# A change to a kernel

A Trainium2 kernel in raw Bass. Each change is traced through the code before it is run; then its result is given, and at the end why.

## The inputs

From the reference program:

~~~python
kernel_name = 'mk_metaformer_d2_conv_nchw128_r4_ab1854'
~~~

The reference program's inputs, by name, type and shape:

~~~text
x: float32 [2, 32, 64, 64]
L0_conv_e0b0c1: float32 [32, 32, 3, 3]
L0_conv_e0b0c2: float32 [32, 32, 3, 3]
L0_conv_e0b1c1: float32 [32, 32, 3, 3]
L0_conv_e0b1c2: float32 [32, 32, 3, 3]
L0_conv_e1b0c1: float32 [32, 32, 3, 3]
L0_conv_e1b0c2: float32 [32, 32, 3, 3]
L0_conv_e1b0ds: float32 [32, 32, 1, 1]
L0_conv_e1b1c1: float32 [32, 32, 3, 3]
L0_conv_e1b1c2: float32 [32, 32, 3, 3]
L0_conv_e2b0c1: float32 [32, 32, 3, 3]
L0_conv_e2b0c2: float32 [32, 32, 3, 3]
L0_conv_e2b0ds: float32 [32, 32, 1, 1]
L0_conv_e2b1c1: float32 [32, 32, 3, 3]
L0_conv_e2b1c2: float32 [32, 32, 3, 3]
L0_conv_dec0w: float32 [32, 32, 2, 2]
L0_conv_dec1w: float32 [32, 32, 2, 2]
L0_ffn_gate_w: float32 [16, 32]
L0_ffn_gate_b: float32 [16]
L0_ffn_weight1: float32 [16, 33, 128]
L0_ffn_weight2: float32 [16, 129, 32]
L1_conv_Wv: float32 [32, 32]
L1_conv_bv: float32 [32]
L1_conv_Wom: float32 [32, 108]
L1_conv_bom: float32 [108]
L1_conv_Wo: float32 [32, 32]
L1_conv_gamma: float32 [32]
L1_conv_beta: float32 [32]
L1_conv_Wc: float32 [32, 32]
L1_ffn_gate_w: float32 [16, 32]
L1_ffn_gate_b: float32 [16]
L1_ffn_weight1: float32 [16, 33, 128]
L1_ffn_weight2: float32 [16, 129, 32]
~~~

## The kernel

This version passes the check below. Parts that the changes do not touch are left out, as marked.

~~~python
import itertools
from contextlib import ExitStack
import numpy as np
import concourse.bass as bass
from concourse import mybir
F32 = mybir.dt.float32
I32 = mybir.dt.int32
ALU = mybir.AluOpType
ACT = mybir.ActivationFunctionType
AX_X = mybir.AxisListType.X
NI, C, HW = 2, 32, 64
R = 4
NY = HW // R
COLS = NI * NY * HW
BANK = 512
NQ = COLS // BANK
EXP, TOPK, HID = 16, 8, 128
TOK = 1024
LOW = -3.0e38
FAR = -1.0e30
G, K, CG = 4, 9, 8
TAPS = K * R * HW
XC, NXC, X0 = 10, 13, -65
NYP, YS0 = 64, -64
XP = XC // 2
TRI = 3 * R * HW
PROWS = 2 * NYP + HW
PCOLS = XC * NXC + HW
WB = HW + XC - 1
PLANE = PROWS * CG * PCOLS
TAPS_FULL = (9, 1, 4)
TAPS_TWO = (6, 2, 2)
LEAD = 2
ZERO = NI * G * PLANE // (128 * 4)
BN_S = float(1.0 / np.sqrt(1.0 + 0.001))
S1 = ["e0b0c1", "e0b0c2", "e0b1c1", "e0b1c2", "e1b0c2", "e1b1c1", "e1b1c2", "e2b0c2", "e2b1c1", "e2b1c2"]
S2 = ["e1b0c1", "e2b0c1"]
DS = ["e1b0ds", "e2b0ds"]
DEC = ["dec0w", "dec1w"]
RAW3 = (len(S1) + len(S2)) * 288
RAWN = RAW3 + 2 * 32 + 2 * 128
def columns(*sizes):
    at, out = 0, {}
    for name, n in sizes:
        out[name] = (at, at + n)
        at += n
    return out, at
CONST, NCONST = columns(
    ("ident", 128), ("chan_mean", 128), ("row_mean", 128), ("same_expert", 128), ("to_expert", 32),
    ("from_expert", 128), ("quarter", 4), ("parity", 2), ("rowsel", 4), ("colsel", 4), ("half", 4),
    ("eps6", 1), ("eps5", 1), ("tapoff", 1), ("ytab", 2 * NYP), ("xtab", XC * NXC),
    ("yabove", 2 * NYP), ("ybelow", 2 * NYP), ("xabove", XP * NXC), ("xbelow", XP * NXC), ("taprow", 3),
    ("fromend", XP * NXC), ("fromstart", XP * NXC), ("notx", 1), ("noty", 1),
    ("xlow", NXC), ("xhigh", NXC))
def constants():
    t = np.zeros((128, NCONST), np.float32)
    def put(name, a):
        lo, hi = CONST[name]
        t[:a.shape[0], lo:hi] = a
    p = np.arange(128)
    put("ident", np.eye(128))
    put("chan_mean", (p[:, None] // 32 == p[None] // 32) / 32.0)
    put("row_mean", (p[:, None] % 32 == p[None] % 32) / 4.0)
    n, q, e = p // 64, p // 16 % 4, p % 16
    same = (n[:, None] == n[None]) & (e[:, None] == e[None])
    put("same_expert", same)
    m = np.arange(32)
    put("to_expert", (n[:, None] == m[None] // 16) & (e[:, None] == m[None] % 16))
    put("from_expert", (m[:, None] // 16 == n[None]) & (m[:, None] % 16 == e[None]))
    put("quarter", q[:, None] == np.arange(4)[None])
    put("parity", q[:, None] % 2 == np.arange(2)[None])
    put("rowsel", p[:, None] // 32 == np.arange(4)[None])
    put("colsel", p[:, None] // 8 % 4 == np.arange(4)[None])
    put("half", np.tile(np.eye(2).reshape(1, 4), (128, 1)))
    put("eps6", np.full((128, 1), 1e-6))
    put("eps5", np.full((128, 1), 1e-5))
    j = np.arange(108) % 27
    k = j % 9
    put("tapoff", np.where(j < 9, k % 3 - 1, np.where(j < 18, k // 3 - 1, 0))[:, None])
    ys = YS0 + np.arange(2 * NYP)
    xs = X0 + np.arange(XC * NXC)
    put("ytab", np.tile(-ys, (128, 1)))
    put("xtab", np.tile(-xs, (128, 1)))
    sp, xp = np.concatenate([ys[0::2], ys[1::2]]), xs[::2]
    put("yabove", np.tile(-sp - 1, (9, 1)))
    put("ybelow", np.tile(sp - 1, (9, 1)))
    put("xabove", np.tile(-xp - 2, (9, 1)))
    put("xbelow", np.tile(xp - 1, (9, 1)))
# ... lines 89 to 92 left out
    put("fromend", np.tile(XP - np.arange(XP * NXC) % XP, (128, 1)))
    put("fromstart", np.tile(np.arange(XP * NXC) % XP + 1, (128, 1)))
    put("xlow", np.tile(-(xs[::XC] + XC), (128, 1)))
    put("xhigh", np.tile(xs[::XC] - 1, (128, 1)))
    return t
def metaformer_kernel(nc, x, convw, gate_w, gate_b, w1, w2, w2b, wv, bv, wom, bom, wo, gamma, beta,
                      wct, consts, out, taps=None):
    with ExitStack() as ctx:
        def sb(name, shape, dt=F32):
            return ctx.enter_context(nc.sbuf_tensor(name, shape, dt))
        def sem(name):
            return ctx.enter_context(nc.semaphore(name))
        planes = nc.dram_tensor("planes", [NI * G * PLANE], F32, kind="Internal").ap()
        om_dram = nc.dram_tensor("om_dram", [108, NI, NY, R * HW], F32, kind="Internal").ap()
        smp_dram = nc.dram_tensor("smp_dram", [NI * G * NY, R * CG * HW], F32, kind="Internal").ap()
        short_dram = nc.dram_tensor("short_dram", [128, COLS], F32, kind="Internal").ap()
        X = sb("X", [128, COLS])
# ... lines 110 to 121 left out
        def area(at, n):
            return arena[:, at:at + n]
        def const(name, parts=128):
            lo, hi = CONST[name]
            return cst[0:parts, lo:hi]
        ident = const("ident")
        raw1 = area(43360, 96).rearrange("p (w c) -> p w c", w=3)
        Wom_r = area(43456, 108)
        raw = area(0, RAWN)
        Tw = area(3776, 3840)
        Sw = area(7616, 1536)
        Ew = area(9152, 512)
        Dw = area(30736, 1024)
        A = [area(10176 + i * 2376, 2376).rearrange("p (n y x) -> p n y x", n=NI, y=NY + 2) for i in range(3)]
        B = [area(26000 + i * 680, 680).rearrange("p (n y x) -> p n y x", n=NI, y=10) for i in range(3)]
        D = [area(28040 + i * 216, 216).rearrange("p (n y x) -> p n y x", n=NI, y=6) for i in range(3)]
        up = area(28688, 2048)
        XCt = area(19200, COLS)
        SQ = area(21248, COLS)
        U = area(23296, COLS)
        W1s = area(31760, 2048)[0:33, :].rearrange("p (e h) -> p e h", e=EXP)
        W2s = area(33808, 512).rearrange("p (e o) -> p e o", e=EXP)
        W2b = area(34320, 16)[0:32, :]
        gb = area(34336, 1)
        graw = area(34338, 16)
        Gw = area(34354, 256).rearrange("p (r h j) -> p r h j", r=R, h=2)
        Gh = area(34610, 64).rearrange("p (h j) -> p h j", h=2)
        LG = area(34680, 1032)
        LGr = area(35712, 1032)
        Ee = area(36744, 1024)
        E2 = area(37768, 1024)
        Pm = area(38792, 1024)
        XTs = area(39816, 2048).rearrange("p (j m) -> p j m", j=16)
        PTs = area(41864, 1024).rearrange("p (j m) -> p j m", j=8)
        FX = area(42888, 470)
        OMs = area(6912, 8192)[0:108, :].rearrange("p (n y r x) -> p n y r x", n=NI, y=NY, r=R)
        VAL = area(15104, COLS)
        T2 = area(17152, COLS)
        SMP = area(25344, COLS)
        SHT = area(27392, COLS)
# ... lines 162 to 175 left out
        NACT = XP * NXC + 3
# ... lines 177 to 180 left out
        kinds = area(36580, 4)[0:NYP, :].rearrange("p (i h) -> p i h", i=2)
        packed = area(36586, NXC)[0:NYP, :]
        rng_cmp = area(36740, 2 * (NXC + NYP))[0:1, :]
        packed_i = packed_i_sb[:, :]
        zeros = area(36744, ZERO)
        zero_bank = area(43264, BANK)
        psA = ctx.enter_context(nc.psum_tensor("psA", [128, COLS], F32))
        psW = ctx.enter_context(nc.psum_tensor("psW", [128, 2, BANK], F32))
        T0 = ctx.enter_context(nc.psum_tensor("T0", [128, BANK], F32))
        T1 = ctx.enter_context(nc.psum_tensor("T1", [128, BANK], F32))
        x_in, cst_in, raw_in, small_in = sem("x_in"), sem("cst_in"), sem("raw_in"), sem("small_in")
        ffn_in = sem("ffn_in")
        zeroed, planes_zero = sem("zeroed"), sem("planes_zero")
        borders = sem("borders")
        w_zero, w_ready, t_ready = sem("w_zero"), sem("w_ready"), sem("t_ready")
        bd_ready = sem("bd_ready")
        ln_mean, ln_cent, ln_sq, ln_var = sem("ln_mean"), sem("ln_cent"), sem("ln_sq"), sem("ln_var")
        ln_std, ln_rstd, ln_out = sem("ln_std"), sem("ln_rstd"), sem("ln_out")
        conv_sum, evac_act, evac_dve, conv_res = sem("conv_sum"), sem("evac_act"), sem("evac_dve"), sem("conv_res")
        up_sum, up_relu, up_mix = sem("up_sum"), sem("up_relu"), sem("up_mix")
        x_upd = sem("x_upd")
        f_gw, f_xt, f_xts, f_lg, f_lgs = sem("f_gw"), sem("f_xt"), sem("f_xts"), sem("f_lg"), sem("f_lgs")
        f_top, f_ex, f_cand, f_ct, f_pack = sem("f_top"), sem("f_ex"), sem("f_cand"), sem("f_ct"), sem("f_pack")
        f_back, f_msk, f_max, f_rest = sem("f_back"), sem("f_msk"), sem("f_max"), sem("f_rest")
        f_exp, f_exp2, f_den, f_rden, f_dif, f_p = (sem("f_exp"), sem("f_exp2"), sem("f_den"), sem("f_rden"),
                                                    sem("f_dif"), sem("f_p"))
        f_pt, f_pts, f_pool, f_pooled = sem("f_pt"), sem("f_pts"), sem("f_pool"), sem("f_pooled")
        f_h, f_gelu, f_o, f_ob, f_ot, f_obs, f_y = (sem("f_h"), sem("f_gelu"), sem("f_o"), sem("f_ob"),
                                                    sem("f_ot"), sem("f_obs"), sem("f_y"))
        f_one = sem("f_one")
        d_val, d_vals, d_vst, d_om, d_oma, d_omv, d_omst, d_dxy = (
            sem("d_val"), sem("d_vals"), sem("d_vst"), sem("d_om"), sem("d_oma"), sem("d_omv"), sem("d_omst"),
            sem("d_dxy"))
        d_short, d_ext, d_all, d_rng, d_cmp = sem("d_short"), sem("d_ext"), sem("d_all"), sem("d_rng"), sem("d_cmp")
        d_kext, d_tr, d_reach, d_act, d_words, words_in = (sem("d_kext"), sem("d_tr"), sem("d_reach"), sem("d_act"),
                                                           sem("d_words"), sem("words_in"))
        hat_abs, hx_ready, hx_free, ay_ready, ay_free = (
# ... lines 218 to 229 left out
        def bank(t, q):
            return t[:, q * BANK:(q + 1) * BANK]
        def inner(t, n, y0, ny, step=1, dx=0, w=None, r0=0, r1=128):
            w = w or t.shape[3] - 2
            nn = slice(0, NI) if n is None else slice(n, n + 1)
            return t[r0:r1, nn, y0:y0 + (ny - 1) * step + 1:step, dx:dx + (w - 1) * step + 1:step]
        CONVS = [("e0b0c1", A[0], A[1], None, None, 64), ("e0b0c2", A[1], A[2], A[0], None, 64),
# ... lines 237 to 241 left out
        CHUNKS = []
        counts = {"act": 0, "dve": 0}
        FIRST_CHUNK = []
# ... lines 245 to 250 left out
        def chunk_out(eng, j):
            _, _, who, n = CHUNKS[j]
            eng.wait_ge(evac_act if who == "act" else evac_dve, n)
        def source_chunks(i, q):
            if i == 0:
                return None
            n = FIRST_CHUNK[i] - FIRST_CHUNK[i - 1]
            return FIRST_CHUNK[i - 1] + ((1 if q < 2 else 3) if n == NQ and CONVS[i][5] == 64 else n - 1)
        def chunk_view(size, q):
            return (q // 2, q % 2 * 8, 8) if size == 64 else (None, 0, size // R)
        def psum_view(j, size):
            n, y0, ny = chunk_view(size, CHUNKS[j][1])
            cols = (1 if n is not None else NI) * ny * size
            return bank(psA, j % NQ)[:, 0:cols].rearrange(
                "p (n y x) -> p n y x", n=1 if n is not None else NI, y=ny)
        T3 = Tw.rearrange("p (v k m) -> p v k m", v=len(S1), k=3)
# ... lines 267 to 269 left out
        raw3 = raw[:, 0:RAW3].rearrange("p (v k e o) -> p v k e o", v=12, k=3, e=3)
# ... lines 271 to 273 left out
        OM_ACT = 12
        OM_OUT = [("act" if k % 2 == 0 or k >= 8 else "dve", k // 2 + 1 if k < 8 else k - 3) for k in range(R * NQ)]
        def om_bank(k):
            return [psW[:, 0], psW[:, 1], T0, T1][k % 4][0:108, :].rearrange("p (y x) -> p y x", x=HW)
        def om_rows(k):
            q, r = divmod(k, R)
            return OMs[:, q // 2, q % 2 * 8:q % 2 * 8 + 8, r, :]
# ... lines 281 to 303 left out
        def load_ffn(sp, f):
            if f == 1:
                sp.wait_ge(d_smp, 2 * NQ)
            sp.dma_start(W1s, w1[f].rearrange("e d h -> d e h")).then_inc(ffn_in, 16)
            sp.dma_start(W2s, w2[f, :, 0:HID].rearrange("e h o -> h e o")).then_inc(ffn_in, 16)
            sp.dma_start(W2b, w2b[f]).then_inc(ffn_in, 16)
            sp.dma_start(gb, bass.AP(gate_b.tensor, f * EXP, [[0, 8], [1, EXP], [1, 1]])).then_inc(ffn_in, 16)
            for r in range(R):
                sp.dma_start(graw[32 * r:32 * r + 32, :], gate_w[f]).then_inc(ffn_in, 16)
        FFN_IN = 16 * (4 + R)
# ... lines 314 to 325 left out
                def others(iy0):
                    with eng.Fori(iy0, yhi) as iy:
                        body(cx, iy, nch, eng.snap(pairs))
                        eng.reg_add(pairs, pairs, 1)
# ... lines 330 to 339 left out
        def load_word(eng, word_reg, cx, iy):
            eng.reg_load(word_reg, words[0:1, bass.ds(iy * NXC + cx, 1)])
            return eng.snap(word_reg)
        def hold(eng, value, lo, hi):
            reg = eng.alloc_register(f"held{next(held)}")
            eng.reg_mov(reg, value)
            return eng.snap(reg, min_val=lo, max_val=hi)
        held = itertools.count()
        def row_fields(eng, w, h):
            b = 8 * h
            return (hold(eng, (w >> b) & 7, 0, XP - 1), hold(eng, (w >> (b + 3)) & 7, 1, XP),
                    hold(eng, (w >> (b + 6)) & 1, 0, 1), hold(eng, ((w >> (b + 7)) & 1) * TRI, 0, TRI))
        def by_kind(eng, full, run):
            with eng.If(full > 0):
                run(TAPS_FULL)
                eng.nop()
            with eng.If(full < 1):
                run(TAPS_TWO)
                eng.nop()
        def counters(eng, names=("pairs_run", "chunks_run")):
            regs = []
            for name in names:
                reg = eng.alloc_register(name)
                eng.reg_mov(reg, 0)
                regs.append(reg)
            return regs
        @block.sync
        def _(sp):
            sp.dma_start(cst[:, :], consts).then_inc(cst_in, 16)
            for n in range(NI):
                for r in range(R):
                    src = bass.AP(x.tensor, n * C * HW * HW + r * HW, [[HW * HW, C], [R * HW, NY], [1, HW]])
                    sp.dma_start(X[32 * r:32 * r + 32, n * 1024:(n + 1) * 1024].rearrange(
                        "p (y x) -> p y x", x=HW), src).then_inc(x_in, 16)
            for r in range(R):
                rows = slice(32 * r, 32 * r + 32)
# ... lines 376 to 388 left out
            for l in range(2):
# ... lines 390 to 396 left out
                def load_bands(cx, iy, nch, done):
                    for h in range(2):
                        sp.wait_ge(v_free[h], done + 1)
                        for ng in range(NI * G):
                            src = bass.AP(planes.tensor, (iy * 2 + h) * (CG * PCOLS) + cx * XC + ng * PLANE,
                                          [[R * CG * PCOLS, NY], [PCOLS, R * CG], [1, WB]])
                            sp.dma_start(Vt[16 * ng:16 * ng + 16, h], src).then_inc(v_loaded[h], 16)
                walk(sp, pairs, chunks, load_bands)
                sp.wait_ge(d_smp, NQ * (l + 1))
                sp.dma_start(smp_dram, SMP).then_inc(d_smst, 16)
                sp.wait_ge(d_smst, 16 * (l + 1))
                for ng in range(NI * G):
                    n, g = divmod(ng, G)
                    src = bass.AP(smp_dram.tensor, ng * NY * 2048, [[HW, 32], [2048, NY], [1, HW]])
                    sp.dma_start(VAL[32 * g:32 * g + 32, n * 1024:(n + 1) * 1024].rearrange(
                        "p (y x) -> p y x", x=HW), src).then_inc(d_smld, 16)
                if l == 1:
                    sp.dma_start(SHT, short_dram).then_inc(d_shld, 16)
# ... lines 415 to 425 left out
        def _(pool):
            for r in range(R):
                pool.dma_start(raw[32 * r:32 * r + 32, :], convw).then_inc(raw_in, 16)
            pool.memset(Tw, 0.0).then_inc(w_zero, 1)
            pool.memset(area(7616, 2048), 0.0).then_inc(w_zero, 1)
            pool.memset(Dw, 0.0).then_inc(w_zero, 1)
            pool.wait_ge(w_zero, 3)
            pool.wait_ge(raw_in, 16 * R)
            made = [0]
            def copy(dst, src):
                if made[0]:
                    pool.wait_ge(w_ready, made[0])
                pool.tensor_copy(dst, src).then_inc(w_ready, 1)
                made[0] += 1
            for ro in range(R):
# ... lines 441 to 479 left out
                        def run(kind):
                            _, _, fold = kind
                            with pool.Fori(lo, hi):
                                n = pool.snap(shifts)
                                pool.wait_ge(ay_middle, done * 2 + (h + 1))
                                for i in range(2):
                                    pool.wait_ge(p_part, n + (LEAD + i + 1))
                                    pool.wait_ge(p_ready, n + (LEAD + i))
                                    a, b = (Pt[:, i, o * 256:(o + fold) * 256] for o in (0, fold))
                                    pool.tensor_tensor(a, a, b, ALU.add).then_inc(p_ready, 1)
                                pool.reg_add(shifts, shifts, 2)
                        by_kind(pool, full, run)
                walk(pool, pairs, chunks, folds)
            pool.wait_ge(planes_zero, 16)
        W_ALL = 22 + 4 + 2 * R
        def banded_act(act):
            act.wait_ge(w_zero, 1)
            act.wait_ge(raw_in, 16 * R)
            for r in range(R):
                lo, hi = max(r - 1, 0), min(r + 2, R)
                src = raw3[32 * r:32 * r + 32, 0:len(S1), :, lo - r + 1:hi - r + 1, :]
                act.activation(T3[32 * r:32 * r + 32, :, :, 32 * lo:32 * hi].rearrange("p v k m -> p (v k) m"),
                               src.rearrange("p v k e o -> p (v k) (e o)"), ACT.Copy).then_inc(t_ready, 1)
        def ln_pe(pe, i, src, ready):
            for q in range(NQ):
                ready(pe, q)
                pe.matmul(bank(psA, q), const("chan_mean"), bank(src, q), start=True, stop=True)\
                    .then_inc(ln_mean, 1)
            for q in range(NQ):
                pe.wait_ge(ln_sq, NQ * i + q + 1)
                pe.matmul(bank(psA, q), const("chan_mean"), bank(SQ, q), start=True, stop=True)\
                    .then_inc(ln_var, 1)
        def ln_act(act, i, eps):
            for q in range(NQ):
                act.wait_ge(ln_cent, NQ * i + q + 1)
                act.activation(bank(SQ, q), bank(XCt, q), ACT.Square).then_inc(ln_sq, 1)
            for q in range(NQ):
                act.wait_ge(ln_var, NQ * i + q + 1)
                act.activation(bank(SQ, q), bank(psA, q), ACT.Sqrt, bias=const(eps)).then_inc(ln_std, 1)
        def ln_dve(dve, i, src, ready, dst):
            for q in range(NQ):
                ready(dve, q)
                dve.wait_ge(ln_mean, NQ * i + q + 1)
                dve.tensor_tensor(bank(XCt, q), bank(src, q), bank(psA, q), ALU.subtract).then_inc(ln_cent, 1)
            for q in range(NQ):
                dve.wait_ge(ln_std, NQ * i + q + 1)
                dve.reciprocal(bank(SQ, q), bank(SQ, q)).then_inc(ln_rstd, 1)
                dve.wait_ge(ln_rstd, NQ * i + q + 1)
                o, a, b = dst(q), bank(XCt, q), bank(SQ, q)
                if len(o.shape) == 3:
                    a, b = (t.rearrange("p (y x) -> p y x", x=HW) for t in (a, b))
                dve.tensor_tensor(o, a, b, ALU.mult).then_inc(ln_out, 1)
        def x_loaded(eng, q):
            if q == 0:
                eng.wait_ge(x_in, 16 * NI * R)
        def x_updated(stage):
            return lambda eng, q: eng.wait_ge(x_upd, NQ * stage + q + 1)
        def unet_pe(pe):
            pe.wait_ge(t_ready, R)
            pe.wait_ge(raw_in, 16 * R)
            pe.wait_ge(borders, 18)
            for j, (i, q, _, _) in enumerate(CHUNKS):
                name, src, _, _, ds_src, size = CONVS[i]
                if i == 0:
                    pe.wait_ge(ln_out, 2 if q < 2 else 4)
                else:
                    chunk_out(pe, source_chunks(i, q))
# ... lines 547 to 568 left out
                else:
# ... lines 570 to 575 left out
                    for k in range(3):
                        mm = pe.matmul(ps[0:32], raw3[96:128, len(S1) + v, k, 2, :],
                                       inner(src, n, 0, ny, 2, k, size, r0=96), start=False, stop=True,
                                       skip_group_check=True, tile_position=(96, 0))
                mm.then_inc(conv_sum, 1)
            chunk_out(pe, len(CHUNKS) - 1)
            for h in range(2):
                for l in range(2):
                    o = bank(psA, 0).rearrange("p (n y a x b) -> p n y a x b", n=NI, y=4, a=2, b=2)[:, :, :, h, :, l]
                    for n in range(NI):
                        mm = pe.matmul(o[:, n], D3[:, 0, h, l, :], inner(D[2], n, 1, 4, 1, 1)[:, 0],
                                       start=True, stop=True, skip_group_check=True)
            mm.then_inc(up_sum, 1)
            pe.wait_ge(up_mix, 1)
            for q in range(NQ):
                n, half = divmod(q, 2)
                for h in range(2):
                    for l in range(2):
                        o = bank(psA, q).rearrange("p (y a x b) -> p y a x b", y=4, a=2, b=2)[:, :, h, :, l]
                        mm = pe.matmul(o, D3[:, 1, h, l, :], inner(B[0], n, 1 + 4 * half, 4, 1, 1)[:, 0],
                                       start=True, stop=True, skip_group_check=True)
                mm.then_inc(up_sum, 1)
        def unet_act(act):
            for j, (i, q, who, _) in enumerate(CHUNKS):
# ... lines 600 to 606 left out
            act.wait_ge(up_sum, 1)
            act.activation(bank(up, 0), bank(psA, 0), ACT.Relu, scale=BN_S * BN_S).then_inc(up_relu, 1)
            for q in range(NQ):
                act.wait_ge(up_sum, q + 2)
                if q == 0:
                    act.wait_ge(up_mix, 1)
                act.activation(bank(up, q), bank(psA, q), ACT.Relu, scale=BN_S * BN_S).then_inc(up_relu, 1)
        def unet_dve(dve):
            done = 0
            for j, (i, q, who, _) in enumerate(CHUNKS):
                if who != "dve":
                    continue
                _, _, dst, res, _, size = CONVS[i]
                n, y0, ny = chunk_view(size, q)
                o, rr, ps = inner(dst, n, y0 + 1, ny, 1, 1), inner(res, n, y0 + 1, ny, 1, 1), psum_view(j, size)
                dve.wait_ge(conv_sum, j + 1)
                if i == 1:
                    dve.wait_ge(ln_out, NQ)
                if done:
                    dve.wait_ge(evac_dve, done)
                if size < 64:
                    chunk_out(dve, FIRST_CHUNK[i] - 2)
                for m in range(o.shape[1]):
                    ins = dve.scalar_tensor_tensor(out=o[:, m], in0=ps[:, m], scalar=BN_S, in1=rr[:, m],
                                                   op0=ALU.mult, op1=ALU.add)
                ins.then_inc(conv_res, 1)
                done += 1
                dve.wait_ge(conv_res, done)
                dve.tensor_scalar(o, o, 0.0, None, ALU.max).then_inc(evac_dve, 1)
            dve.wait_ge(evac_dve, done)
            dve.wait_ge(up_relu, 1)
            for n in range(NI):
                o = inner(B[0], n, 1, 8, 1, 1)[:, 0]
                ins = dve.scalar_tensor_tensor(
                    out=o, in0=inner(B[2], n, 1, 8, 1, 1)[:, 0], scalar=BN_S,
                    in1=bank(up, 0)[:, n * 256:(n + 1) * 256].rearrange("p (y x) -> p y x", x=32),
                    op0=ALU.mult, op1=ALU.add)
            ins.then_inc(up_mix, 1)
            for q in range(NQ):
                n, half = divmod(q, 2)
                u3 = bank(up, q).rearrange("p (y x) -> p y x", x=HW)
                dve.wait_ge(up_relu, q + 2)
                dve.scalar_tensor_tensor(out=u3, in0=inner(A[0], n, 1 + 8 * half, 8, 1, 1)[:, 0], scalar=BN_S,
                                         in1=u3, op0=ALU.mult, op1=ALU.add).then_inc(up_mix, 1)
                dve.wait_ge(up_mix, q + 2)
                dve.tensor_tensor(bank(X, q), bank(X, q), bank(up, q), ALU.add).then_inc(x_upd, 1)
# ... lines 653 to 668 left out
        OB = FX[:, 396:460].rearrange("p (h o) -> p h o", h=2)
        def ffn_pe(pe, f):
            for j in range(16):
                pe.wait_ge(ln_out, NQ * (1 if f == 0 else 3) + j // 4 + 1)
                mm = pe.transpose(psA[:, 128 * j:128 * j + 128], U[:, 128 * j:128 * j + 128], ident)
                if j % 4 == 3:
                    mm.then_inc(f_xt, 1)
            pe.wait_ge(f_gw, 2 * f + 2)
            for b in range(2):
                for pr in range(4):
                    for r in range(R):
                        for h in range(2):
# ... lines 681 to 683 left out
                            mm = pe.matmul(o, Gw[:, r, h, :],
                                           U[:, at:at + 128].rearrange("p (y x) -> p y x", x=HW),
                                           start=r == 0 and h == 0, stop=r == 3 and h == 1,
                                           skip_group_check=True, tile_position=(0, 32 * pr))
                mm.then_inc(f_lg, 1)
            pe.wait_ge(f_ex, f + 1)
            pe.matmul(T0[0:32, 0:32], const("to_expert"), spread, start=True, stop=True).then_inc(f_cand, 1)
            pe.wait_ge(f_pack, 2 * f + 2)
            pe.matmul(T1[:, 0:33], const("from_expert", 32), pack, start=True, stop=True).then_inc(f_back, 1)
            pe.wait_ge(f_exp, f + 1)
            pe.matmul(T0[:, 0:1], const("same_expert"), esum, start=True, stop=True).then_inc(f_den, 1)
            for j in range(8):
                pe.wait_ge(f_p, 2 * f + j // 4 + 1)
                mm = pe.transpose(psW[:, j // 4, 128 * (j % 4):128 * (j % 4) + 128], Pm[:, 128 * j:128 * j + 128],
                                  ident)
                if j % 4 == 3:
                    mm.then_inc(f_pt, 1)
            pe.wait_ge(f_xts, NQ * (f + 1))
            pe.wait_ge(f_pts, 2 * (f + 1))
            for n in range(NI):
                for quarter in range(4):
                    for b in range(2):
                        for r in range(R):
                            at = n * 64 + quarter * 16
                            mm = pe.matmul(T1[0:32, n * 16:n * 16 + 16],
# ... lines 709 to 711 left out
                                           skip_group_check=True)
            mm.then_inc(f_pool, 1)
            pe.wait_ge(f_pooled, f + 1)
            for e in range(EXP):
                mm = pe.matmul(T0[:, 2 * e:2 * e + 2], W1s[:, e, :], pooled[:, e:e + 17:16], start=True, stop=True,
                               skip_group_check=True)
            mm.then_inc(f_h, 1)
            pe.wait_ge(f_gelu, f + 1)
            for e in range(EXP):
                mm = pe.matmul(T1[0:32, 2 * e:2 * e + 2], W2s[:, e, :], hid[:, 2 * e:2 * e + 2], start=True,
                               stop=True, skip_group_check=True)
            mm.then_inc(f_o, 1)
            pe.wait_ge(f_ob, f + 1)
            pe.transpose(T0[:, 0:32], oexp, ident[0:32, 0:32]).then_inc(f_ot, 1)
            pe.wait_ge(f_obs, f + 1)
            for q in range(NQ):
                for h in range(2):
                    for r in range(R):
                        o = psA[32 * r:32 * r + 32, q * BANK + h * 256:q * BANK + h * 256 + 256]
                        mm = pe.matmul(o.rearrange("p (b t) -> p b t", b=2), OB[32 * q:32 * q + 32, h, :],
                                       Pm[32 * q:32 * q + 32, :].rearrange("p (b r t) -> p b r t", b=2, r=R)[:, :, r],
                                       start=True, stop=True, skip_group_check=True,
                                       tile_position=(32 * q, 32 * r))
                mm.then_inc(f_y, 1)
        def ffn_act(act, f):
            if f == 0:
# ... lines 738 to 742 left out
            act.wait_ge(f_max, f + 1)
            act.activation(Ee, LG[:, 0:TOK], ACT.Exp, bias=nmax, accum_out=esum).then_inc(f_exp, 1)
            act.wait_ge(f_rest, f + 1)
            act.activation(E2, LGr[:, 0:TOK], ACT.Exp, bias=nmax).then_inc(f_exp2, 1)
            for b in range(2):
                act.wait_ge(f_pt, 2 * f + b + 1)
                act.activation(PTs[:, 4 * b:4 * b + 4, :].rearrange("p j m -> p (j m)"), psW[:, b, :], ACT.Copy)\
                    .then_inc(f_pts, 1)
            act.wait_ge(f_h, f + 1)
            act.activation(hid, T0[:, 0:32], ACT.Gelu).then_inc(f_gelu, 1)
        def ffn_dve(dve, f):
            if f == 0:
# ... lines 755 to 767 left out
            for b in range(2):
                dve.wait_ge(f_lg, 2 * f + b + 1)
                dve.tensor_scalar(LG[:, b * BANK:(b + 1) * BANK], psW[:, b, :], gb, None, ALU.add).then_inc(f_lgs, 1)
            dve.wait_ge(f_lgs, 2 * f + 2)
            dve.wait_ge(f_one, 2 * f + 2)
# ... lines 773 to 778 left out
            dve.wait_ge(f_cand, f + 1)
            dve.tensor_copy(cand, T0[0:32, 0:32]).then_inc(f_ct, 1)
            dve.wait_ge(f_ct, 3 * f + 1)
            dve.max(best, cand).then_inc(f_ct, 1)
# ... lines 783 to 787 left out
            dve.wait_ge(f_back, f + 1)
            dve.tensor_scalar(nmax, T1[:, 32:33], -1.0, None, ALU.mult).then_inc(f_max, 1)
            dve.tensor_tensor(picked.rearrange("p (q j) -> p q j", q=4),
                              T1[:, 0:32].rearrange("p (q j) -> p q j", q=4),
# ... lines 792 to 802 left out
            dve.wait_ge(f_den, f + 1)
            dve.reciprocal(rden, T0[:, 0:1]).then_inc(f_rden, 1)
            dve.wait_ge(f_exp2, f + 1)
            for b in range(2):
# ... lines 807 to 878 left out
            def add_values(n, i):
                pe.wait_ge(m_ready, n + (LEAD + i + 1))
                for q in range(NQ):
                    mm = pe.matmul(bank(psA, q), ident, bank(Mt[:, i % 2], q), start=False, stop=True,
                                   skip_group_check=True)
                mm.then_inc(acc_sum, 1)
# ... lines 885 to 888 left out
                    def run(kind):
                        _, _, left = kind
                        with pe.Fori(lo, hi):
                            n = pe.snap(shifts)
                            for i in range(2):
                                pe.wait_ge(p_ready, n + (LEAD + i + 1))
                                for k in range(left):
                                    mm = pe.matmul(psW[:, i, 0:256], ident, Pt[:, i, k * 256:(k + 1) * 256],
                                                   start=k == 0, stop=k == left - 1, skip_group_check=True)
                                mm.then_inc(w_sum, 1)
                                add_values(n, i - 1)
                            pe.reg_add(shifts, shifts, 2)
# ... lines 901 to 916 left out
        def dcn_act(act, l, pairs, chunks, abses, start_pair, word_reg):
# ... lines 918 to 933 left out
            def hat(dst, src, shift, done):
                act.activation(dst, src, ACT.Abs, bias=shift).then_inc(hat_abs, 1)
                act.wait_ge(hat_abs, act.snap(abses) + 1)
                act.reg_add(abses, abses, 1)
                act.activation(dst, dst, ACT.Relu, bias=1.0, scale=-1.0).then_inc(done, 1)
            def row_hat(iy, h, done):
                act.wait_ge(ay_free, done * 2 + (h + 1))
                hat(ay[:, h, :], dy, const("ytab")[:, bass.ds(iy * 2 + h, 1)], ay_ready)
# ... lines 942 to 954 left out
            def row_hats(cx, iy, nch, done):
                for h in range(2):
                    row_hat(iy, h, done)
            walk(act, pairs, chunks, row_hats, first=first_hats)
            act.wait_ge(d_varm, l + 1)
            act.wait_ge(d_dev, 3 * l + 3)
            act.activation(small[:, 11:12], T1[:, 0:1], ACT.Sqrt, bias=const("eps5")).then_inc(d_std, 1)
            act.wait_ge(d_sc, 4 * l + 4)
            for q in range(NQ):
# ... lines 964 to 969 left out
        OWN_STEPS = 37
        def dcn_dve(dve, l, pairs, chunks, shifts, column, turn, word_reg):
# ... lines 972 to 998 left out
            def step(ins):
                ins.then_inc(d_cmp, 1)
                own[0] += 1
            def settle():
                dve.wait_ge(d_cmp, OWN_STEPS * l + own[0])
# ... lines 1004 to 1017 left out
            dve.wait_ge(d_kext, 2 * (l + 1))
            dve.tensor_scalar(small[:, 0:2], ext, const("notx"), None, ALU.add).then_inc(d_ext, 1)
            dve.tensor_scalar(small[:, 2:4], ext, const("noty"), None, ALU.add).then_inc(d_ext, 1)
            dve.wait_ge(d_tr, l + 1)
            step(dve.tensor_copy(ext_g, T0[0:9, 0:16].rearrange("p (i g) -> p i g", i=4)))
# ... lines 1023 to 1100 left out
            def product(h, c, n, i, hats, off, kind):
                taps, fold, _ = kind
                w = taps * R * HW
                dve.wait_ge(hx_ready, hats + (i + 1))
                dve.wait_ge(w_sum, n + (LEAD + i - 1))
                dve.tensor_tensor(Pt[:, i, 0:w], ay[:, h, bass.ds(off, w)] if taps < K else ay[:, h, :],
                                  hxs[:, bass.ds(c * TAPS + off if taps < K else c * TAPS, w)],
                                  ALU.mult).then_inc(p_mult, 1)
                dve.wait_ge(p_mult, n + (LEAD + i + 1))
                a, b = (Pt[:, i, o * 256:(o + fold) * 256] for o in (taps - 2 * fold, taps - fold))
                dve.tensor_tensor(a, a, b, ALU.add).then_inc(p_part, 1)
            def weigh(h, c, n, i):
                dve.wait_ge(w_sum, n + (LEAD + i + 1))
                dve.wait_ge(acc_sum, n + (LEAD + i - 1))
                w = psW[:, i % 2, 0:256].rearrange("p (r o x) -> p r o x", r=R, o=1)
                dve.tensor_tensor(Mt[:, i % 2].rearrange("p (r c x) -> p r c x", r=R, c=CG),
                                  Vt[:, h, :, bass.ds(c, HW)].rearrange("p (r c) x -> p r c x", r=R),
                                  w.broadcast_to([128, R, CG, HW]), ALU.mult).then_inc(m_ready, 1)
            def find_start(cx, iy):
                dve.reg_mov(turn, ((load_word(dve, word_reg, cx, iy) & 7) * -1 + XP) & 7)
            def hats_before(nch, jp):
                return hold(dve, nch * XC + ((dve.snap(turn) + jp) % XP) * 2, 0, 1 << 20)
# ... lines 1123 to 1160 left out
            def chunk_done():
                dve.wait_ge(p_mult, dve.snap(shifts) + LEAD)
                dve.sem_inc(hx_free, 1)
# ... lines 1164 to 1168 left out
            for q in range(NQ):
                dve.tensor_copy(bank(SMP, q), bank(psA, q)).then_inc(d_smp, 1)
            for q in range(NQ):
                dve.wait_ge(d_wo, NQ * l + q + 1)
                dve.bn_stats(stats[:, q, :], bank(psA, q)).then_inc(d_st, 1)
            dve.wait_ge(d_st, NQ * (l + 1))
            dve.bn_aggr(small[:, 8:10], stats[:, :, :]).then_inc(d_agg, 1)
            dve.wait_ge(d_mean, l + 1)
            dve.tensor_tensor(small[:, 12:13], small[:, 8:9], T0[:, 0:1], ALU.subtract).then_inc(d_dev, 1)
            dve.wait_ge(d_dev, 3 * l + 1)
            dve.tensor_tensor(small[:, 12:13], small[:, 12:13], small[:, 12:13], ALU.mult).then_inc(d_dev, 1)
# ... lines 1180 to 1182 left out
            dve.wait_ge(d_std, l + 1)
            dve.reciprocal(small[:, 13:14], small[:, 11:12]).then_inc(d_sc, 1)
            dve.wait_ge(d_sc, 4 * l + 1)
            dve.tensor_tensor(small[:, 13:14], small[:, 13:14], vecs[:, 1:2], ALU.mult).then_inc(d_sc, 1)
            dve.wait_ge(d_sc, 4 * l + 2)
            dve.tensor_tensor(small[:, 15:16], T0[:, 0:1], small[:, 13:14], ALU.mult).then_inc(d_sc, 1)
            dve.wait_ge(d_sc, 4 * l + 3)
            dve.tensor_tensor(small[:, 14:15], vecs[:, 2:3], small[:, 15:16], ALU.subtract).then_inc(d_sc, 1)
            if l == 1:
# ... lines 1192 to 1195 left out
                for q in range(NQ):
                    dve.wait_ge(d_wc, q + 1)
                    dve.tensor_tensor(bank(X, q), bank(X, q), bank(psA, q), ALU.add).then_inc(x_upd, 1)
        LN_FOR = [(0, x_loaded, "eps6"), (1, x_updated(0), "eps5"), (2, x_updated(1), "eps6"),
                  (3, x_updated(2), "eps5")]
        @block.tensor
        def _(pe):
            pe.wait_ge(cst_in, 16)
            pairs, chunks, shifts, word_reg = counters(pe, ("pairs_run", "chunks_run", "shifts_run", "word"))
            ln_pe(pe, 0, X, x_loaded)
            unet_pe(pe)
            ln_pe(pe, 1, X, x_updated(0))
            ffn_pe(pe, 0)
            ln_pe(pe, 2, X, x_updated(1))
            for l in range(2):
                dcn_pe(pe, l, pairs, chunks, shifts, word_reg)
            ln_pe(pe, 3, X, x_updated(2))
            ffn_pe(pe, 1)
# ... lines 1214 to 1219 left out
            ln_act(act, 0, "eps6")
            unet_act(act)
            ln_act(act, 1, "eps5")
            ffn_act(act, 0)
            ln_act(act, 2, "eps6")
            for l in range(2):
                dcn_act(act, l, pairs, chunks, abses, start_pair, word_reg)
            ln_act(act, 3, "eps5")
            ffn_act(act, 1)
        @block.vector
        def _(dve):
            dve.wait_ge(cst_in, 16)
            pairs, chunks, shifts, column, turn, word_reg = counters(
                dve, ("pairs_run", "chunks_run", "shifts_run", "last_column", "turn", "word"))
            for t in A + B + D:
                ny, w = t.shape[2], t.shape[3]
                dve.memset(t[:, :, 0:ny:ny - 1, :], 0.0).then_inc(borders, 1)
                dve.memset(t[:, :, 1:ny - 1, 0:w:w - 1], 0.0).then_inc(borders, 1)
            ln_dve(dve, 0, X, x_loaded,
                   lambda q: inner(A[0], q // 2, 1 + q % 2 * 8, 8, 1, 1)[:, 0])
            unet_dve(dve)
            ln_dve(dve, 1, X, x_updated(0), lambda q: bank(U, q))
            ffn_dve(dve, 0)
            ln_dve(dve, 2, X, x_updated(1), lambda q: bank(U, q))
            for l in range(2):
                dcn_dve(dve, l, pairs, chunks, shifts, column, turn, word_reg)
            ln_dve(dve, 3, X, x_updated(2), lambda q: bank(U, q))
            ffn_dve(dve, 1)
def prepare(inputs):
    def a(name):
        return np.asarray(inputs[name])
    w3 = np.stack([a("L0_conv_" + n) for n in S1 + S2])
    w3 = w3.transpose(2, 0, 4, 3, 1)[:, :, :, ::-1, :].reshape(C, RAW3)
    ds = np.stack([a("L0_conv_" + n)[:, :, 0, 0] for n in DS]).transpose(2, 0, 1).reshape(C, 64)
    dec = np.stack([a("L0_conv_" + n) for n in DEC]).transpose(1, 0, 4, 3, 2).reshape(C, 256)
    wom = a("L1_conv_Wom").reshape(C, G, 27)
    bom = a("L1_conv_bom").reshape(1, G, 27)
    def planes(t):
        off = t[:, :, 0:18].reshape(-1, G, K, 2).transpose(0, 1, 3, 2).reshape(-1, G, 18)
        return np.concatenate([off, t[:, :, 18:27]], axis=2).reshape(-1, 108)
# ... lines 1260 to 1278 left out
def kernel(**inputs):
    import concourse.bacc as _bacc
    from concourse.bass_utils import run_bass_kernel_spmd as _run
    nc = _bacc.Bacc("TRN2", target_bir_lowering=False, num_devices=1)
    arrays, args = {}, []
    for name, a in prepare(inputs).items():
        arrays[f"in_{name}"] = a
        args.append(nc.dram_tensor(f"in_{name}", a.shape, mybir.dt.from_np(a.dtype), kind="ExternalInput").ap())
    out = nc.dram_tensor("out_x", (NI, C, HW, HW), F32, kind="ExternalOutput").ap()
    metaformer_kernel(nc, *args, out)
    return _run(nc, [arrays], core_ids=[0]).results[0]["out_x"]
~~~

## The check

Each version is built for the chip and then run in the instruction-level simulator with its race detector on. The run must end, and the outputs must be finite and agree with the reference within bounds. A version can fail by a data race, a semaphore race, a deadlock, NaN or inf, wrong values, a read of memory that it has not written, or a refusal by the build. The simulator fills memory that was never written with NaN and refuses most reads of bytes that still belong to an earlier tile.

## Change 1, to the kernel above

~~~diff
--- before.py
+++ after.py
@@ -46,7 +46,7 @@
         at += n
     return out, at
 CONST, NCONST = columns(
-    ("ident", 128), ("chan_mean", 128), ("row_mean", 128), ("same_expert", 128), ("to_expert", 32),
+    ("ident", 128), ("chan_mean", 128), ("chan_mean4", 4), ("row_mean", 128), ("same_expert", 128), ("to_expert", 32),
     ("from_expert", 128), ("quarter", 4), ("parity", 2), ("rowsel", 4), ("colsel", 4), ("half", 4),
     ("eps6", 1), ("eps5", 1), ("tapoff", 1), ("ytab", 2 * NYP), ("xtab", XC * NXC),
     ("yabove", 2 * NYP), ("ybelow", 2 * NYP), ("xabove", XP * NXC), ("xbelow", XP * NXC), ("taprow", 3),
@@ -60,6 +60,7 @@
     p = np.arange(128)
     put("ident", np.eye(128))
     put("chan_mean", (p[:, None] // 32 == p[None] // 32) / 32.0)
+    put("chan_mean4", (p[:, None] // 32 == np.arange(4)[None]) / 32.0)
     put("row_mean", (p[:, None] % 32 == p[None] % 32) / 4.0)
     n, q, e = p // 64, p // 16 % 4, p % 16
     same = (n[:, None] == n[None]) & (e[:, None] == e[None])
@@ -139,6 +140,8 @@
         XCt = area(19200, COLS)
         SQ = area(21248, COLS)
         U = area(23296, COLS)
+        ln_sd = area(25400, 64)
+        ln_rs = area(25464, 64)
         W1s = area(31760, 2048)[0:33, :].rearrange("p (e h) -> p e h", e=EXP)
         W2s = area(33808, 512).rearrange("p (e o) -> p e o", e=EXP)
         W2b = area(34320, 16)[0:32, :]
@@ -196,6 +199,7 @@
         bd_ready = sem("bd_ready")
         ln_mean, ln_cent, ln_sq, ln_var = sem("ln_mean"), sem("ln_cent"), sem("ln_sq"), sem("ln_var")
         ln_std, ln_rstd, ln_out = sem("ln_std"), sem("ln_rstd"), sem("ln_out")
+        ln_wide, ln_spread = sem("ln_wide"), sem("ln_spread")
         conv_sum, evac_act, evac_dve, conv_res = sem("conv_sum"), sem("evac_act"), sem("evac_dve"), sem("conv_res")
         up_sum, up_relu, up_mix = sem("up_sum"), sem("up_relu"), sem("up_mix")
         x_upd = sem("x_upd")
@@ -495,11 +499,18 @@
         def banded_act(act):
             act.wait_ge(w_zero, 1)
             act.wait_ge(raw_in, 16 * R)
-            for r in range(R):
+            for r in (0, 3):
                 lo, hi = max(r - 1, 0), min(r + 2, R)
                 src = raw3[32 * r:32 * r + 32, 0:len(S1), :, lo - r + 1:hi - r + 1, :]
                 act.activation(T3[32 * r:32 * r + 32, :, :, 32 * lo:32 * hi].rearrange("p v k m -> p (v k) m"),
                                src.rearrange("p v k e o -> p (v k) (e o)"), ACT.Copy).then_inc(t_ready, 1)
+        def banded_dve(dve):
+            dve.wait_ge(w_zero, 1)
+            dve.wait_ge(raw_in, 16 * R)
+            for r in (1, 2):
+                src = raw3[32 * r:32 * r + 32, 0:len(S1), :, 0:3, :]
+                dve.tensor_copy(T3[32 * r:32 * r + 32, :, :, 32 * r - 32:32 * r + 64].rearrange(
+                    "p v k m -> p (v k) m"), src.rearrange("p v k e o -> p (v k) (e o)")).then_inc(t_ready, 1)
         def ln_pe(pe, i, src, ready):
             for q in range(NQ):
                 ready(pe, q)
@@ -507,15 +518,24 @@
                     .then_inc(ln_mean, 1)
             for q in range(NQ):
                 pe.wait_ge(ln_sq, NQ * i + q + 1)
-                pe.matmul(bank(psA, q), const("chan_mean"), bank(SQ, q), start=True, stop=True)\
-                    .then_inc(ln_var, 1)
+                for m in range(4 * q, 4 * q + 4):
+                    mm = pe.matmul(T0[:, 4 * m:4 * m + 4], SQ[:, 128 * m:128 * m + 128], const("chan_mean4"),
+                                   start=True, stop=True, skip_group_check=True)
+                mm.then_inc(ln_var, 1)
+            for q in range(NQ):
+                pe.wait_ge(ln_spread, NQ * i + q + 1)
+                for m in range(4 * q, 4 * q + 4):
+                    mm = pe.matmul(psA[:, 128 * m:128 * m + 128],
+                                   SQ[:, 128 * m:128 * m + 128], ident, start=True, stop=True, skip_group_check=True)
+                mm.then_inc(ln_wide, 1)
         def ln_act(act, i, eps):
             for q in range(NQ):
                 act.wait_ge(ln_cent, NQ * i + q + 1)
                 act.activation(bank(SQ, q), bank(XCt, q), ACT.Square).then_inc(ln_sq, 1)
             for q in range(NQ):
                 act.wait_ge(ln_var, NQ * i + q + 1)
-                act.activation(bank(SQ, q), bank(psA, q), ACT.Sqrt, bias=const(eps)).then_inc(ln_std, 1)
+                act.activation(ln_sd[:, 16 * q:16 * q + 16], T0[:, 16 * q:16 * q + 16], ACT.Sqrt, bias=const(eps))\
+                    .then_inc(ln_std, 1)
         def ln_dve(dve, i, src, ready, dst):
             for q in range(NQ):
                 ready(dve, q)
@@ -523,9 +543,14 @@
                 dve.tensor_tensor(bank(XCt, q), bank(src, q), bank(psA, q), ALU.subtract).then_inc(ln_cent, 1)
             for q in range(NQ):
                 dve.wait_ge(ln_std, NQ * i + q + 1)
-                dve.reciprocal(bank(SQ, q), bank(SQ, q)).then_inc(ln_rstd, 1)
+                dve.reciprocal(ln_rs[:, 16 * q:16 * q + 16], ln_sd[:, 16 * q:16 * q + 16]).then_inc(ln_rstd, 1)
                 dve.wait_ge(ln_rstd, NQ * i + q + 1)
-                o, a, b = dst(q), bank(XCt, q), bank(SQ, q)
+                dve.tensor_copy(bank(SQ, q).rearrange("p (m c) -> p m c", c=C),
+                                ln_rs[:, 16 * q:16 * q + 16].rearrange("p (m c) -> p m c", c=1).broadcast_to(
+                                    [128, 16, C])).then_inc(ln_spread, 1)
+            for q in range(NQ):
+                dve.wait_ge(ln_wide, NQ * i + q + 1)
+                o, a, b = dst(q), bank(XCt, q), bank(psA, q)
                 if len(o.shape) == 3:
                     a, b = (t.rearrange("p (y x) -> p y x", x=HW) for t in (a, b))
                 dve.tensor_tensor(o, a, b, ALU.mult).then_inc(ln_out, 1)
@@ -1235,6 +1260,7 @@
                 ny, w = t.shape[2], t.shape[3]
                 dve.memset(t[:, :, 0:ny:ny - 1, :], 0.0).then_inc(borders, 1)
                 dve.memset(t[:, :, 1:ny - 1, 0:w:w - 1], 0.0).then_inc(borders, 1)
+            banded_dve(dve)
             ln_dve(dve, 0, X, x_loaded,
                    lambda q: inner(A[0], q // 2, 1 + q % 2 * 8, 8, 1, 1)[:, 0])
             unet_dve(dve)
~~~

### Trace

1. The hunks, in order.
   - CONST gains `("chan_mean4", 4)`, and `put` fills it: NCONST grows by 4 columns.
   - `ln_sd = area(25400, 64)` and `ln_rs = area(25464, 64)` are new arena views.
   - `ln_wide` and `ln_spread` are new semaphores.
   - `banded_act` keeps r = 0 and 3. The new `banded_dve` does r = 1 and 2 into T3, incrementing `t_ready`.
   - `ln_pe` sends the variance to 16 narrow matmuls in T0 columns 0:64, then adds 16 matmuls of SQ against `ident` into psA.
   - `ln_act` takes Sqrt from T0 into `ln_sd`.
   - `ln_dve` reciprocates into `ln_rs`, spreads into SQ, and multiplies by psA in a separate loop.
   - `banded_dve(dve)` is called after the border memsets.

2. Constants. All later offsets come from `columns`, so they shift together. `put("chan_mean4", (p[:, None] // 32 == np.arange(4)[None]) / 32.0)` is [128, 4] and fits its slot. Growth is 16 bytes per partition.

3. `banded_dve` indices. For r = 1 the old lo, hi are 0, 3 with source 0:3. The new destination is 0:96 with source 0:3. For r = 2 the old lo, hi are 1, 4 with source 0:3, and the new destination is 32:128. They match. Could `t_ready` be met by the wrong increments? There are two from ACT and two from DVE, and `pe.wait_ge(t_ready, R)` needs all four. DVE waits on `w_zero` and `raw_in`, as ACT does; the first `w_zero` increment comes from the Tw memset, the first on the Pool queue. Pool supplies both without waiting for DVE in the printed lines, so nothing there cycles.

4. `ln_sd`, `ln_rs` bytes. They cover 25400 to 25528. U ends at 23296 + 2048 = 25344 and B starts at 26000. SMP is 25344 to 27392 and overlaps. Is SMP live at LN 3? SMP is written by DVE in the DCN and read by `sp.dma_start(smp_dram, SMP)`, whose end SP awaits with `d_smst` before reloading VAL. The later DCN output leads to `x_upd`, which starts LN 3. LN 2 finishes before the DCN fills SMP. Lines 162 to 175 and 177 to 180 are left out, so other tenants there cannot be checked.

5. Arithmetic. `pe.matmul(T0[:, 4 * m:4 * m + 4], SQ[:, 128 * m:128 * m + 128], const("chan_mean4"), ...)` gives T0[j, 4m + r] = the mean of the squares over the 32 channels of group r at column 128m + j. For q = 0 the Sqrt reads columns 0:16, that is m = 0..3; for q = 3 it reads 48:64, m = 12..15. The spread puts `ln_rs[j, 4m + r]` at SQ[j, 128m + 32r + c]. The matmul against `ident` transposes it: psA[32r + c, 128m + j]. That is the wanted factor for every partition and column. All groups are single start/stop matmuls, so clearing the bank's bits loses no partial sum.

6. SQ reuse. DVE spreads over SQ bank q after `ln_std` reaches q + 1. That follows `ln_var` q + 1, carried by the last of that bank's four matmuls, and the Trainium skill says matmuls complete in program order. The next LN's Square follows `ln_cent` from DVE, which runs after this LN's `ln_wide` waits, so PE has finished reading SQ.

7. psA reuse. The wide matmuls of bank q follow `ln_spread` q + 1. The subtract that read bank q led to `ln_cent`, `ln_sq` and so to an earlier PE wait. DVE multiplies bank q after all four matmuls of that bank; the next four go to bank q + 1. Afterwards chunk 0 of the convs writes bank 0 after `pe.wait_ge(ln_out, 2 ...)`, chunk 2 writes bank 2 after 4, and the FFN transposes wait for `j // 4 + 1`. Each bank has been read by then.

8. T0 against its other users. Before LN 2, PE has passed `f_obs`. Before LN 3 the T0 mean was read by DVE in the `d_dev` and `d_sc` lines ahead of `x_upd`. No clash across phases shows in the printed lines.

9. T0 inside one LN. T0 is [128, 512] fp32, 2 KiB per partition, one bank. The old variance used `bank(psA, q)`, a separate bank per q. Now all four q share T0. Can PE write T0 while ACT reads it? PE for group q waits only `pe.wait_ge(ln_sq, NQ * i + q + 1)`. ACT reads group q after `ln_var` q + 1.
   - First LN, i = 0. ACT issues Squares 0, 1, 2, 3, raising `ln_sq` to 4. It then waits `ln_var` >= 1 and reads T0[:, 0:16].
   - PE group 0 goes at `ln_sq` 1, group 1 at 2, group 2 at 3. Group 3 can begin only at `ln_sq` 4, when Square 3 completes.
   - ACT's Sqrt 0 needs only `ln_var` 1, which group 0 gave long before, so it too becomes runnable at about the end of Square 3.
   - PE writes T0[:, 48:64] on all 128 partitions, and ACT reads T0[:, 0:16] on the same 128 partitions, with no wait between.

   Does any line order them? PE never waits on `ln_std` in this loop; its next wait, `ln_spread`, comes after all 16 matmuls. ACT would need `ln_var` 4 before Sqrt 0, and it asks for 1. The middle trip is no better: Sqrt 1 asks for `ln_var` 2, which says nothing of group 3.

10. Do disjoint columns excuse it? No: the Trainium skill states that a TensorE write and a ScalarE read of the same bank and the same 32-partition quadrant collide even at disjoint columns, with an error and wrong data for the reader. All four quadrants are shared here. The overlap is likely in time as well, since both accesses are released by the same Square 3.

11. Remaining places. The spread's operands are SBUF, 3-D, with an inner zero step on the source, and DVE may read that. The multiply has one PSUM input, XCt being in SBUF. The reciprocal and the copy are separated by `dve.wait_ge(ln_rstd, ...)`. Every wait has a producer that does not depend on it, so no deadlock is seen.

12. Weighing. The arithmetic, the reuse of SQ and psA, and the banded copies hold. The fault is in the first LN: PE group 3 and ACT's Sqrt 0 use T0's single bank unordered, which the old bank-per-q layout avoided. It is met before any other suspected place. The forecast is a PSUM bank conflict reported as a data race. The doubt left is whether the detector counts disjoint columns of one bank.

Verdict before the run: it fails with a data race (chance of passing: 17 in 100).

### Result

The version failed with a data race.

~~~text
PsumBankConflict: PSUM bank conflict (core 0): Activation READ(T0) and the earlier PE WRITE(T0) both use PSUM bank 6, partitions 0-31, and nothing orders them: the earlier instruction is PE instruction #16 and engine Activation is only synchronized with PE instructions through #8.
Prior Instruction I-1155 :  PE Matmult out=[dt.float32@T0_set+44:[[512, 128], [1, 4]]] in=[dt.float32@cst_set+256:[[1502, 128], [1, 4]], dt.float32@arena_set+22656:[[47936, 128], [1, 128]]] start_tensor_calc=True stop_tensor_calc=True tile_size=(128, 128) tile_position=(0, 0)  update:S[ln_var]++1
Current Instruction I-2902 : ACT Activation wait:S[ln_var]>=1 out=[dt.float32@arena_set+25400:[[47936, 128], [1, 16]]] in=[dt.float32@T0_set:[[512, 128], [1, 16]], dt.float32@cst_set+694:[[1502, 128], [1, 1]], 1, 0] func=ActivationFunctionType.Sqrt  update:S[ln_std]++1
~~~

## Trying a fix

Step 9 found this. The prior write at T0 offset 44 is m = 11, group 2's last matmul and PE's #16; `ln_var` >= 1 covers only #8, m = 3. ACT must wait for all four groups before its first T0 read.

~~~diff
--- before.py
+++ after.py
@@ -533,6 +533,6 @@
                 act.wait_ge(ln_cent, NQ * i + q + 1)
                 act.activation(bank(SQ, q), bank(XCt, q), ACT.Square).then_inc(ln_sq, 1)
-            for q in range(NQ):
-                act.wait_ge(ln_var, NQ * i + q + 1)
+            act.wait_ge(ln_var, NQ * (i + 1))
+            for q in range(NQ):
                 act.activation(ln_sd[:, 16 * q:16 * q + 16], T0[:, 16 * q:16 * q + 16], ACT.Sqrt, bias=const(eps))\
                     .then_inc(ln_std, 1)
~~~

All 16 writes of T0 now precede the first Sqrt, and PE writes T0 again only after the `ln_spread` waits that follow the Sqrts. The four Squares are issued before the new wait, so it cannot block its own producers. In psA each multiply reads a bank already filled. The remaining doubt is a second fault in left-out lines, such as arena tenants or the DCN's first use of psA. Chance of passing: 85 in 100.

The patched version passed the check.

The run confirms the cure: with one wait for all four groups, no PE write to T0 is unordered with a Sqrt (the patched version was not run on a chip). It gives up the overlap of early Sqrts with later groups. The cause's "ACT must wait for all four groups" is too strong: PE could instead wait for `ln_std` of each group before it writes the next, in `ln_pe`.

## Why change 1 failed

The rule goes by bank and quadrant, not by address: the Trainium skill's PSUM page says that a TensorE write and a ScalarE read there need an order even at disjoint columns. Before the change `bank(psA, q)` gave each group its own bank, so a wait for the group's own increment was enough.

A chip would be harmed whenever the two accesses overlap. A TensorE write against a ScalarE read then raises `PSUM_COLLISION`, disjoint columns included, and the reader mostly gets wrong data. How often the two would overlap in this kernel has not been measured.

The trace in hindsight. The forecast was right. Step 9 decided it, with step 10 supplying the rule for disjoint columns. Steps 9 and 12 named group 3 as the writer that meets Sqrt 0 (step 12: "PE group 3 and ACT's Sqrt 0"), while the reported write belongs to group 2. Groups 1 and 2 are equally unordered with Sqrt 0, so the cause stands and the named pair was incomplete. Step 3's "the Tw memset, the first on the Pool queue" is true only of the memsets: four `pool.dma_start` calls into `raw` precede it on that queue. Its conclusion holds. The result settles step 12's doubt: the detector does count disjoint columns of one bank. Step 4 rested partly on left-out lines; the patched version keeps `ln_sd` and `ln_rs` at the same bytes and passes.

To carry over. When a change packs per-chunk matmul outputs that had a PSUM bank each into one bank, check that each reader on another engine waits for every matmul that writes that bank in a 32-partition quadrant it reads, or that the later ones wait for the reader; disjoint columns do not separate them.
